# A change to a kernel

A Trainium2 kernel in raw Bass. Each change is traced through the code before it is run; then its result is given, and at the end why.

## The inputs

From the reference program:

~~~python
kernel_name = 'mk_prb_d4_jaxref_r8_629be7'
~~~

The reference program's inputs, by name, type and shape:

~~~text
L0_attn_x: float32 [4, 256, 512]
L0_attn_wq: float32 [512, 512]
L0_attn_wk: float32 [512, 512]
L0_attn_wv: float32 [512, 512]
L0_attn_wo: float32 [512, 512]
L0_ffn_gate_qweight: int32 [64, 1376]
L0_ffn_gate_scales: float32 [4, 1376]
L0_ffn_gate_qzeros: int32 [4, 172]
L0_ffn_gate_g_idx: int32 [512]
L0_ffn_up_qweight: int32 [64, 1376]
L0_ffn_up_scales: float32 [4, 1376]
L0_ffn_up_qzeros: int32 [4, 172]
L0_ffn_up_g_idx: int32 [512]
L0_ffn_down_qweight: int32 [172, 512]
L0_ffn_down_scales: float32 [10, 512]
L0_ffn_down_qzeros: int32 [10, 64]
L0_ffn_down_g_idx: int32 [1376]
L1_attn_w_qkv: float32 [768, 512]
L1_attn_b_qkv: float32 [768]
L1_attn_w_o: float32 [512, 512]
L1_attn_b_o: float32 [512]
L1_ffn_W_gate: float32 [1376, 512]
L1_ffn_W_up: float32 [1376, 512]
L1_ffn_W_down: float32 [512, 1376]
L2_attn_Wq: float32 [512, 4096]
L2_attn_bq: float32 [4096]
L2_attn_Wk: float32 [512, 4096]
L2_attn_bk: float32 [4096]
L2_attn_Wv: float32 [512, 4096]
L2_attn_bv: float32 [4096]
L2_attn_Wo: float32 [4096, 512]
L2_attn_bo: float32 [512]
L2_attn_gq: float32 [4096]
L2_attn_gk: float32 [4096]
L2_ffn_w1: float32 [1376, 512]
L2_ffn_w3: float32 [1376, 512]
L2_ffn_w2: float32 [512, 1376]
L2_ffn_lora_A1: float32 [16, 512]
L2_ffn_lora_B1: float32 [1376, 16]
L2_ffn_lora_A3: float32 [16, 512]
L2_ffn_lora_B3: float32 [1376, 16]
L2_ffn_lora_A2: float32 [16, 1376]
L2_ffn_lora_B2: float32 [512, 16]
L3_attn_wq_w: float32 [512, 512]
L3_attn_wq_b: float32 [512]
L3_attn_wk_w: float32 [16, 512]
L3_attn_wk_b: float32 [16]
L3_attn_wv_w: float32 [16, 512]
L3_attn_wv_b: float32 [16]
L3_attn_wo_w: float32 [512, 512]
L3_attn_wo_b: float32 [512]
L3_ffn_w1: float32 [1792, 512]
L3_ffn_w1_scale: float32 [14, 4]
L3_ffn_w3: float32 [1792, 512]
L3_ffn_w3_scale: float32 [14, 4]
L3_ffn_w2: float32 [512, 1792]
L3_ffn_w2_scale: float32 [4, 14]
~~~

## The kernel

This version passes the check below. Parts that the changes do not touch are left out, as marked.

~~~python
from contextlib import ExitStack
import numpy as np
import concourse.bass as bass
from concourse import mybir
P = 128
BATCH, SEQ, D = 4, 256, 512
TOK = BATCH * SEQ
HALF = 512
NH = TOK // HALF
KT = D // P
SLOTS = 4
HEADS, HD = 32, 16
# ... lines 13 to 43 left out
C_ID, C_MEAN, C_MEAN2 = 0, 128, 256
# ... lines 45 to 51 left out
C_WIDTH = 1568
LORA_PARTS = ((1, 1, 2, 2, 3, 1), (1, 2, 1, 2, 1, 3))
LORA_ROWS = RANK * 6
def constants():
    c = np.zeros((P, C_WIDTH), np.float32)
    c[:, C_ID:C_ID + P] = np.eye(P)
    c[:, C_MEAN:C_MEAN + P] = 1.0 / D
# ... lines 59 to 63 left out
    half = ang[:, np.arange(P) % (HD // 2)].T
# ... lines 65 to 84 left out
        self.sem, self.by = sem, by
# ... lines 86 to 91 left out
    norm = None
    heads = None
def build(nc, t, out):
    ctx = ExitStack()
    with ctx:
# ... lines 97 to 111 left out
        cst = sb("cst", [P, C_WIDTH])
        shift = sb("shift", [P, 1], I32)
        ident = cst[:, C_ID:C_ID + P]
# ... lines 115 to 190 left out
        col_nat = cst[:, C_COS0:C_COS0 + 5 * H2].rearrange("p (n i) -> p n i", n=5)
# ... lines 192 to 240 left out
        banks = ctx.enter_context(nc.psum_tensor("banks", [P, 8, 512], F32))
        bank = [banks[:, i, :] for i in range(8)]
        spread = [banks[:, i:i + 2, :].rearrange("p b (k x c) -> p (b k) x c", k=2, x=2) for i in (0, 6)]
        turn_bank = [bank[0], bank[1]]
        acc = [[bank[2], bank[3]], [bank[4], bank[5]]]
# ... lines 246 to 282 left out
        step_a = sig("step_a", "pe")
        step_b = sig("step_b", "dve")
        step_c = sig("step_c", "act")
        step_d = sig("step_d", "dve")
        step_e = sig("step_e", "act")
# ... lines 288 to 411 left out
        def dve_turn(dve, s, i, j, parts):
# ... lines 413 to 434 left out
            for r, c in parts:
                ins = nc.vector.tensor_tensor(s.tw[r, j % 2, c], s.tw[r, j % 2, c], turn_bank[j % 2][r, c], ALU.add)
# ... lines 437 to 559 left out
        def sp_start(sp):
# ... lines 561 to 563 left out
            get(cst_in, cst[:, 0:C_COS0], t["cst"][:, 0:C_COS0])
            get(cst_in, cst[:, C_IDX:C_WIDTH], t["cst"][:, C_IDX:C_WIDTH])
# ... lines 566 to 569 left out
        def sp_rope_tables(sp):
            sp.dma_start(cst[:, C_COS0:C_IDX], t["cst"][:, C_COS0:C_IDX]).then_inc(rope_in.sem, 16)
# ... lines 572 to 622 left out
        def act_start(act, s):
            act.wait_ge(cst_in.sem, cst_in.count)
            nc.scalar.activation(ident16[:, :], ident, ACT.Copy)
            nc.scalar.activation(mask16[:, :], cst[:, C_MASK:C_MASK + P], ACT.Copy)
# ... lines 627 to 629 left out
                    nc.scalar.activation(xT[:, k, at(half)], bank[X_BANKS[half][k % 2]][:, :], ACT.Copy).then_inc(out_read.sem, 1)
            nc.scalar.activation(ln_spare[:, 0:1], cst[:, C_MEAN:C_MEAN + 1], ACT.Sqrt)
        def dve_start(dve):
            nc.vector.memset(hot_f[:, :], 0.0)
            nc.vector.memset(packed[:, :].bitcast(F32), 0.0).then_inc(cleared.sem, 1)
            nc.vector.memset(eps[:, 0:1], LN_EPS)
            nc.vector.memset(eps[:, 1:2], RMS_EPS)
            nc.vector.memset(hot16[:, :], 0.0).then_inc(hot_done.sem, 1)
            dve.wait_ge(cst_in.sem, cst_in.count)
            dve.wait_ge(tables_in.sem, tables_in.count)
            dve_hots(dve)
            dve_scales(dve, 0)
        def pool_start(pool, norm):
            nc.gpsimd.memset(scale_f[:, :], 0.0).then_inc(cleared.sem, 1)
            nc.gpsimd.memset(table[:, :, :], 0.0).then_inc(table_clear.sem, 1)
            pool.wait_ge(table_clear.sem, 2)
            pool.wait_ge(scales_in.sem, scales_in.count)
            pool_scale_part(pool)
            for half in range(NH):
                for k in range(1, KT):
                    pool_sum(pool, norm, half, k)
            pool.wait_ge(scale_cut.sem, 2)
            pool_scale_part(pool)
        def plan_start():
            s = Stage()
            s.out0, s.x0 = out_read.reserve(KT * NH), x_turned.reserve(KT * NH)
            return s
        def pe_end(pe, s):
            for n in range(TOK // P):
                if n >= 2:
                    pe.wait_ge(out_read.sem, s.out0 + n - 1)
                for k in range(KT):
                    mm = nc.tensor.transpose(turn_bank[n % 2][:, k * P:(k + 1) * P],
                                             xT[:, k, n * P:(n + 1) * P], ident)
                mm.then_inc(step_a.sem, 1)
        def dve_end(dve, s):
            for n in range(TOK // P):
                dve.wait_ge(step_a.sem, s.a0 + n + 1)
                nc.vector.tensor_copy(x_nat[:, n, :], turn_bank[n % 2][:, :]).then_inc(out_read.sem, 1)
        def sp_end(sp, s):
            for n in range(TOK // P):
                sp.wait_ge(out_read.sem, s.out0 + n + 1)
                sp.dma_start(out_rows[:, n, :], x_nat[:, n, :]).then_inc(io.sem, 16)
            sp.wait_ge(io.sem, io.count + 16 * (TOK // P))
        def plan_end():
            s = Stage()
            s.out0, s.a0 = out_read.reserve(TOK // P), step_a.reserve(TOK // P)
            return s
        def plan_norm(src, place, order):
            s = Stage()
# ... lines 680 to 686 stand in the diff
        LN_OPEN = ("mean0", "mean1", "var0", "spread0", "var1", "spread1")
        LN_CLOSE = ("mean0", "var0", "spread0", "mean1", "var1", "spread1")
        TTS = HALF // P
        def ln_turn(s, what, half):
            return s.a0 + s.order.index(f"{what}{half}") + 1
        def pool_sum(pool, s, half, k):
            pool.wait_ge(out_read.sem, s.src + KT * half + k + 1)
            first = xT[:, 0, at(half)]
            if k > 1:
                pool.wait_ge(ln_sums.sem, s.s0 + (KT - 1) * half + k - 1)
                first = s.sum[:, half, :]
            nc.gpsimd.tensor_tensor(s.sum[:, half, :], first, xT[:, k, at(half)], ALU.add).then_inc(ln_sums.sem, 1)
        def pe_mean(pe, s, half):
            pe.wait_ge(ln_sums.sem, s.s0 + (KT - 1) * (half + 1))
            nc.tensor.matmul(acc[1][half][:, :], cst[:, C_MEAN:C_MEAN + P], s.sum[:, half, :], start=True, stop=True)\
              .then_inc(step_a.sem, 1)
        def dve_centre(dve, s, half):
            dve.wait_ge(step_a.sem, ln_turn(s, "mean", half))
            for k in range(KT):
                nc.vector.tensor_tensor(s.cen[:, k, at(half)], xT[:, k, at(half)], acc[1][half][:, :], ALU.subtract)\
                  .then_inc(step_b.sem, 1)
        def act_squares(act, s, half):
            if half:
                act.wait_ge(step_a.sem, ln_turn(s, "var", 0))
# ... lines 711 to 727 stand in the diff
            nc.scalar.activation(ln_rows[:, half, :], acc[1][half][:, 0:TTS], ACT.Sqrt, bias=eps[:, 0:1]).then_inc(step_c.sem, 1)
        def dve_inverse(dve, s, half):
# ... lines 730 to 736 stand in the diff
            mm.then_inc(step_a.sem, 1)
        def dve_scale_x(dve, s, half):
            dve.wait_ge(step_a.sem, ln_turn(s, "spread", half))
            for k in range(KT):
                nc.vector.tensor_tensor(s.cen[:, k, at(half)], s.cen[:, k, at(half)], acc[1][half][:, :], ALU.mult)\
# ... lines 742 to 748 stand in the diff
            nc.vector.tensor_tensor(xn_lo[:, k, at(half)], s.cen[:, k, at(half)], xn_hi[:, k, at(half)].bitcast(F32), ALU.subtract)\
             .then_inc(xn_done[k % 2].sem, 1)
        def dve_low_x(dve, s, half):
            for k in range(KT):
                low_x(dve, s, half, k)
        def pe_xn(pe, s, half, k):
            pe.wait_ge(xn_done[k % 2].sem, s.xn0[k % 2] + KT // 2 * half + k // 2 + 1)
        def pe_close(pe, s, up, work):
            for part in range(2):
                work(0, part)
            pe_mean(pe, s, 0)
            if up.adapters:
                pe_up_delta(pe, up, 2, 2, 1)
            for part in range(2):
                work(1, part)
            for part in range(2):
                work(2, part)
            pe_var(pe, s, 0)
            work(3, 0)
            pe_spread_inv(pe, s, 0)
            work(3, 1)
        def act_close(act, s, up):
            nc.scalar.activation(ln_spare[:, 0:1], eps[:, 0:1], ACT.Sqrt)
            act_hi(act, up, 0, 0, ALL)
            act_squares(act, s, 0)
            act_hi(act, up, 1, 1, ALL)
            act_root(act, s, 0)
            act_hi(act, up, 2, 2, ALL)
            act_high_x(act, s, 0)
        def dve_close(dve, s, up, evacuate):
# ... lines 779 to 785 stand in the diff
            dve_inverse(dve, s, 0)
            dve_turn(dve, up, 2, 2, ALL)
            dve_scale_x(dve, s, 0)
            low_x(dve, s, 0, 0)
            low_x(dve, s, 0, 1)
            evacuate(3)
            low_x(dve, s, 0, 2)
            low_x(dve, s, 0, 3)
            dve_lo(dve, up, 2, 2, ALL)
            dve_turn(dve, up, 3, 3, ALL)
        def pool_close(pool, s):
            for k in range(1, KT):
                pool_sum(pool, s, 0, k)
            for k in range(1, KT - 1):
                pool_sum(pool, s, 1, k)
            pool_sum(pool, s, 1, KT - 1)
        def plan_up(width, mode, dmas, gate, up, h, sgf, tw=None, adapters=False, scales=None):
            nf = -(-width // P)
            s = plan_chunks(2 * nf, mode, dmas, tw, adapters)
            s.nf, s.width, s.gate, s.up, s.h, s.sg, s.hf = nf, width, gate, up, h, sgf[:, 0], sgf[:, 1]
            s.scales, s.behind, s.then = scales, None, None
            s.half00 = half0.reserve(2 * nf)
            s.gate0, s.up0 = gate_read.reserve(2 * nf), up_read.reserve(2 * nf)
            s.hhi0, s.hlo0 = h_hi_done.reserve(2 * nf), h_lo_done.reserve(2 * nf)
            s.rounds, s.tail = nf // 2, nf % 2
            return s
        def up_rounds(eng, s, ahead, work, opening, lead=LEAD, first=0, pair=None, more=0, seam=None):
            def step(i, j, at_h, leads):
                if leads:
                    ahead(i + lead, (j + lead) % SLOTS, at_h + (j + lead) // 2)
                if seam and isinstance(i, int):
                    seam(s.n - i)
                work(i, j, at_h + j // 2)
            def body(it):
                for j in range(SLOTS):
                    step(4 * it + j, j, 2 * it, True)
            if opening:
                for j in range(lead):
                    ahead(j, j % SLOTS, j // 2)
                return
            if pair:
                for i in range(s.n):
                    step(i, i % SLOTS, i // SLOTS * 2, i + lead < s.n)
                    if i % 2:
                        pair(i // 2)
                return
            rounds = s.rounds - (1 if lead <= LEAD else 2)
            loop(eng, first, rounds, body)
            for i in range(4 * rounds, s.n):
                step(i, i % SLOTS, i // 4 * 2, i + lead < s.n + more)
# ... lines 836 to 843 left out
        def turn_loads(w, c0, c1):
            n, kts = w.shape[0] // QUADS, -(-(c1 - c0) // P)
            if n == QUAD and c1 - c0 == w.shape[1]:
# ... lines 847 to 849 left out
            for b in range(QUADS):
                xs = range(c0 // QUAD + b, c1 // QUAD, QUADS)
# ... lines 852 to 882 left out
        def pe_up_half(pe, s, i, half, ks=range(KT)):
            to = acc[i % 2][half]
# ... lines 885 to 891 left out
        def pe_up_half_first(pe, s, i, half):
            to = acc[i % 2][half]
            pe.wait_ge(lo.sem, s.lo0 + i + 1)
            for x, (w, r) in enumerate(((w_hi, xn_hi), (w_lo, xn_hi), (w_hi, xn_lo))):
                for k in range(KT):
                    if x == 0:
                        pe.wait_ge(step_e.sem, s.norm.e0 + KT * half + k + 1)
# ... lines 899 to 931 left out
        def pe_up(pe, s, opening=False, first=0):
            def work(i, j, ft):
# ... lines 934 to 936 left out
                pe_chunk(pe, s, i, j, [P] * KT, xn, acc[j % 2], norm=s.norm if j == 0 and not first else None)
# ... lines 938 to 947 left out
        def act_gate(act, s, half):
            nc.scalar.activation(s.sg[:, half, :], acc[0][half][:, :], ACT.Silu).then_inc(gate_read.sem, 1)
        def act_h(act, s, ft, half):
            nc.scalar.activation(s.h[0][:, bass.ds(ft, 1), at(half)].rearrange("p o c -> p (o c)"),
                                 s.hf[:, half, :], ACT.Copy).then_inc(h_hi_done.sem, 1)
        def act_up_first(act, s):
            act_hi(act, s, 3, 3, ALL)
            act.wait_ge(half0.sem, s.half00 + 1)
            act_gate(act, s, 0)
            nc.scalar.activation(ln_spare[:, 1:2], eps[:, 0:1], ACT.Sqrt)
            act_squares(act, s.norm, 1)
            act.wait_ge(up_read.sem, s.up0 + 1)
            act_h(act, s, 0, 0)
            act_root(act, s.norm, 1)
            act.wait_ge(half0.sem, s.half00 + 3)
            act_gate(act, s, 0)
            act_high_x(act, s.norm, 1)
            act.wait_ge(up_read.sem, s.up0 + 2)
            act_h(act, s, 1, 0)
            act.wait_ge(used.sem, s.used0 + 1)
            act_gate(act, s, 1)
            act_hi(act, s, 4, 0, ALL)
            act.wait_ge(up_read.sem, s.up0 + 3)
            act_h(act, s, 0, 1)
            act_hi(act, s, 5, 1, ALL)
            act.wait_ge(used.sem, s.used0 + 3)
            act_gate(act, s, 1)
            act_hi(act, s, 6, 2, ALL)
            act.wait_ge(up_read.sem, s.up0 + 4)
            act_h(act, s, 1, 1)
        def act_up(act, s, opening=False, first=0, pair=None):
            def work(i, j, ft):
                for half in range(NH):
                    if j % 2 == 0:
                        if half == 0:
                            act.wait_ge(half0.sem, s.half00 + i + 1)
                            act.wait_ge(up_read.sem, s.up0 + 2 * ft)
                        else:
                            act.wait_ge(used.sem, s.used0 + i + 1)
                        act_gate(act, s, half)
                    else:
                        act.wait_ge(up_read.sem, s.up0 + 2 * ft + half + 1)
                        act_h(act, s, ft, half)
            def down_ahead(left):
                if left == 1:
                    act_hi(act, s.then, 0, 0, parts_of(s.then, 0))
            up_rounds(act, s, lambda i, j, ft: act_hi(act, s, i, j, ALL), work, opening, first=first, pair=pair,
                      seam=down_ahead if s.then else seam_act(act, s))
        def dve_gated(dve, s, half):
            nc.vector.tensor_tensor(s.hf[:, half, :], s.sg[:, half, :], acc[1][half][:, :], ALU.mult).then_inc(up_read.sem, 1)
        def dve_up_first(dve, s):
            dve_lo(dve, s, 3, 3, ALL)
            dve_centre(dve, s.norm, 1)
            dve.wait_ge(half0.sem, s.half00 + 2)
# ... lines 1002 to 1008 stand in the diff
            dve_turn(dve, s, 4, 0, ALL)
            dve.wait_ge(half0.sem, s.half00 + 4)
            dve.wait_ge(h_lo_done.sem, s.hlo0 + 1)
            dve.wait_ge(gate_read.sem, s.gate0 + 2)
            dve_gated(dve, s, 0)
            dve_turn(dve, s, 5, 1, ALL)
            dve.wait_ge(used.sem, s.used0 + 2)
            dve.wait_ge(gate_read.sem, s.gate0 + 3)
            dve_gated(dve, s, 1)
            dve_lo(dve, s, 4, 0, ALL)
            dve_turn(dve, s, 6, 2, ALL)
            dve_lo(dve, s, 5, 1, ALL)
            dve_turn(dve, s, 7, 3, ALL)
            dve.wait_ge(used.sem, s.used0 + 4)
            dve.wait_ge(h_lo_done.sem, s.hlo0 + 3)
            dve.wait_ge(gate_read.sem, s.gate0 + 4)
            dve_gated(dve, s, 1)
            dve_lo(dve, s, 6, 2, ALL)
        def dve_up(dve, s, opening=False, first=0, pair=None):
            def ahead(i, j, ft):
                if s.mode == "dequant":
                    dve_dequant(dve, s, i, j, ALL)
                    return
                dve_lo(dve, s, i - 1, (j - 1) % SLOTS, ALL)
                if not isinstance(i, int) or i < s.n:
                    dve_turn(dve, s, i, j, ALL)
            def work(i, j, ft):
                if j % 2 == 0:
                    return
                for half in range(NH):
                    if half == 0:
                        dve.wait_ge(half0.sem, s.half00 + i + 1)
                        dve.wait_ge(h_lo_done.sem, s.hlo0 + 2 * ft)
                    else:
                        dve.wait_ge(used.sem, s.used0 + i + 1)
                    dve.wait_ge(gate_read.sem, s.gate0 + 2 * ft + half + 1)
                    dve_gated(dve, s, half)
            def down_ahead(left):
                if left == 1:
                    dve_unpack(dve, s.then, 0, 0, parts_of(s.then, 0))
                    dve_dequant(dve, s.then, 0, 0, parts_of(s.then, 0))
            up_rounds(dve, s, ahead, work, opening, LEAD if s.tw is None else LEAD_TURN, first, pair, 1,
                      down_ahead if s.then else seam_dve(dve, s))
        def pool_up_scale(pool, s, i, j, ft):
            if s.scales is not None:
                pool_scale(pool, s, i, j, D, s.scales[:, j % 2, bass.ds(ft, 1), :].rearrange("p o k -> p (o k)"))
        def pool_h(pool, s, ft, half):
            o = [x[:, bass.ds(ft, 1), at(half)].rearrange("p o c -> p (o c)") for x in s.h]
            nc.gpsimd.tensor_tensor(o[1], s.hf[:, half, :], o[0].bitcast(F32), ALU.subtract).then_inc(h_lo_done.sem, 1)
# ... lines 1058 to 1097 left out
        def pe_wo_half(pe, s, half, m, ks=range(KT)):
# ... lines 1099 to 1104 left out
            for k in ks:
                r_hi, r_lo = s.rhs(k, half, P)
                for x, (w, r) in enumerate(((w_hi, r_hi), (w_hi, r_lo), (w_lo, r_hi))):
                    mm = nc.tensor.matmul(acc[m % 2][half][:, :], w[:, m, k * P:(k + 1) * P], r, start=k == 0 and x == 0,
# ... lines 1109 to 1111 left out
        def pe_wo(pe, s, norm=None, up=None):
# ... lines 1113 to 1122 left out
        def dve_wo_tile(dve, s, half, m):
            dve.wait_ge((half0, used)[half].sem, (s.half00, s.used0)[half] + m + 1)
            x, a, b = xT[:, m, at(half)], acc[m % 2][half][:, :], s.chunks[m].get("bias")
            if b is None:
                ins = nc.vector.tensor_tensor(x, a, x, ALU.add)
            else:
                ins = nc.vector.scalar_tensor_tensor(x, a, b, x, ALU.add, ALU.add)
            ins.then_inc(out_read.sem, 1)
        def dve_wo(dve, s, norm=None, up=None):
# ... lines 1132 to 1144 left out
        def act_wo(act, s, norm=None, up=None):
# ... lines 1146 to 1149 left out
        def plan_proj(chunks, mode, n_tiles, rhs, engine, up=None, tw=None):
# ... lines 1151 to 1183 left out
        def pe_proj(pe, s, opening=False):
# ... lines 1185 to 1189 left out
            def work(i, j, c):
# ... lines 1191 to 1198 left out
                pe_chunk(pe, s, i, j, c["rows"], lambda k, half: s.rhs(c["k0"] + k, half, c["rows"][k]),
                         acc[c["tile"] % 2], c["first"], c["last"], s.norm if i == 0 else None)
# ... lines 1201 to 1210 left out
        def act_proj(act, s, opening=False):
            def work(i, j, c):
# ... lines 1213 to 1216 left out
                for half in range(NH):
# ... lines 1218 to 1220 left out
                    nc.scalar.activation(dst, acc[c["tile"] % 2][half][0:n, :], ACT.Identity,
# ... lines 1222 to 1228 left out
        def dve_proj(dve, s, opening=False):
# ... lines 1230 to 1237 left out
            def work(i, j, c):
# ... lines 1239 to 1242 left out
                for half in range(NH):
                    sums_ready(dve, s, i, c["tile"], half)
                    x = xT[:, c["tile"], at(half)]
                    a = acc[c["tile"] % 2][half][:, :]
                    if c.get("bias") is None:
                        ins = nc.vector.tensor_tensor(x, a, x, ALU.add)
                    else:
                        ins = nc.vector.scalar_tensor_tensor(x, a, c["bias"], x, ALU.add, ALU.add)
# ... lines 1251 to 1307 left out
        def table_column(n, rows=TABLE_ROWS):
            return cst[0:rows, n:n + 1]
# ... lines 1310 to 1322 left out
        def dve_hots(dve):
# ... lines 1324 to 1328 left out
            nc.vector.tensor_tensor(h, i, n, ALU.add).then_inc(hot_done.sem, 1)
# ... lines 1330 to 1332 left out
            for name, row, groups in TABLES:
                rows, n_in = slice(row, row + 4 * groups), F0 if name == "down" else D
                nc.vector.tensor_scalar(hot16[rows, HOT[name]:HOT[name] + n_in], hot_f[rows, 0:n_in],
                                        cst[rows, C_GROUP:C_GROUP + 1], None, ALU.is_equal).then_inc(hot_done.sem, 1)
# ... lines 1337 to 1340 left out
        def dve_scales(dve, part):
            r = slice(0, TABLE_ROWS)
            dve.wait_ge(scale_done.sem, part + 2)
            nc.vector.scalar_tensor_tensor(scale_f[r, :], table[r, 1, :], table_column((C_PART2, C_PART3)[part]), scale_f[r, :],
                                           ALU.mult, ALU.add).then_inc(scale_cut.sem, 1)
# ... lines 1346 to 1349 left out
        def plan_heads(proj, m, rope):
# ... lines 1351 to 1357 left out
            s.a0, s.b0, s.c0, s.d0 = (x.reserve(s.turned) for x in (step_a, step_b, step_c, step_d))
# ... lines 1359 to 1364 left out
        def pe_heads(pe, proj, i):
# ... lines 1366 to 1369 left out
            for half in range(NH):
# ... lines 1371 to 1374 left out
                for j in range(4):
                    tt = 4 * half + j
                    mm = nc.tensor.transpose(bank[6 + n % 2][:, j * P:(j + 1) * P], x[:, tt * P:(tt + 1) * P], ident)
                mm.then_inc(v_ready.sem, 1)
        def act_heads(act, proj, i):
            s = proj.heads
            if s.split.early[i]:
                if s.rope:
                    act.wait_ge(step_d.sem, s.d0 + max(n for n in range(s.at_once) if s.ropes[n][0] == i) + 1)
# ... lines 1384 to 1411 left out
        def dve_shuffle(dve, proj, n):
# ... lines 1413 to 1416 left out
            if 2 <= n < s.at_once:
                dve.wait_ge(step_d.sem, s.d0 + n - 1)
            nc.vector.stream_shuffle(rot, v, [q ^ s.rope[2] for q in range(32)]).then_inc(step_a.sem, 1)
        def rope_cos(eng, e, s, n):
            v, _ = rope_part(s, n)
            eng.wait_ge(step_a.sem, s.a0 + n + 1)
            e.tensor_tensor(seqs(v), seqs(v), bcast(cst[:, s.rope[0]:s.rope[0] + SEQ], 2), ALU.mult).then_inc(step_c.sem, 1)
        def rope_sin(eng, e, s, n):
            _, rot = rope_part(s, n)
            eng.wait_ge(step_a.sem, s.a0 + n + 1)
            e.tensor_tensor(seqs(rot), seqs(rot), bcast(cst[:, s.rope[1]:s.rope[1] + SEQ], 2), ALU.mult).then_inc(step_b.sem, 1)
        def rope_add(eng, e, s, n):
            v, rot = rope_part(s, n)
            eng.wait_ge(step_b.sem, s.b0 + n + 1)
            eng.wait_ge(step_c.sem, s.c0 + n + 1)
            e.tensor_tensor(v, v, rot, ALU.add).then_inc(step_d.sem, 1)
# ... lines 1433 to 1457 left out
        def act_shift_rows(act, proj):
            s, rows = proj.heads, slice(ROWS, P)
            act.wait_ge(used.sem, proj.used0)
            for h in range(HPC):
                for half in range(NH):
                    ins = nc.scalar.activation(st_ks[rows, h // 2, h % 2, at(half)], cst[rows, 0:HALF], ACT.Identity,
                                               bias=cst[rows, C_NEG + h:C_NEG + h + 1], scale=0.0)
# ... lines 1465 to 1467 left out
        def plan_in0(norm):
# ... lines 1469 to 1472 left out
            s.a0, s.b0, s.c0, s.d0 = (x.reserve(n) for x in (step_a, step_b, step_c, step_d))
# ... lines 1474 to 1487 left out
        def pe_in0(pe, s, up):
# ... lines 1489 to 1491 left out
            def products(n, pairs):
                tile, half = PIECES[n]
                for at_, (k, w, r) in pairs:
                    mm = nc.tensor.matmul(acc[tile % 2][half][:, :], w[:, tile % SLOTS, k * P:(k + 1) * P], r[:, k, at(half)],
# ... lines 1496 to 1507 left out
            def first(n):
# ... lines 1509 to 1511 left out
                for at_, (k, w, r) in order:
                    if at_ < KT:
                        pe.wait_ge(step_e.sem, norm.e0 + KT * half + k + 1)
# ... lines 1515 to 1551 left out
        def act_piece(act, s, n):
# ... lines 1553 to 1558 left out
            nc.scalar.activation(x[:, at(half)], acc[tile % 2][half][:, :], ACT.Copy, scale=HD ** -0.5 if kind == "k" else 1.0)\
              .then_inc(out_read.sem, 1)
        def act_piece_high(act, s, n):
            tile, half = PIECES[n]
            act.wait_ge(step_d.sem, s.d0 + n + 1)
# ... lines 1564 to 1587 left out
            act_high_x(act, norm, 1)
            act_piece(act, s, 3)
            act_piece(act, s, 4)
            high(4)
            act_piece(act, s, 5)
            high(5)
            act_piece(act, s, 6)
            high(6)
            act_zeros(act)
            act_piece(act, s, 7)
            high(7)
            act_piece(act, s, 8)
            act_piece_high(act, s, 0)
            act_piece_high(act, s, 1)
            for n in range(9, 12):
                act_piece(act, s, n)
            act_piece(act, s, 12)
            act_piece(act, s, 13)
            act_hi(act, up, 0, 0, ALL)
            act_piece(act, s, 14)
            act_hi(act, up, 1, 1, ALL)
            act_piece(act, s, 15)
            act_hi(act, up, 2, 2, ALL)
        def piece_parts(n):
            tile, half = PIECES[n]
            return heads0.tiles[tile][2][:, at(half)], rot0[:, n % 2, :]
        def dve_rotate(dve, s, pieces):
            for n in pieces:
                v, rot = piece_parts(n)
                dve.wait_ge(out_read.sem, s.out0 + n + 1)
                if n >= 2:
                    dve.wait_ge(step_d.sem, s.d0 + n - 1)
                nc.vector.stream_shuffle(rot, v, [q ^ HD // 2 for q in range(32)]).then_inc(step_a.sem, 1)
            for n in pieces:
                v, rot = piece_parts(n)
                dve.wait_ge(step_a.sem, s.a0 + n + 1)
                nc.vector.tensor_tensor(seqs(v), seqs(v), bcast(cst[:, C_COS0:C_COS0 + SEQ], 2), ALU.mult).then_inc(step_c.sem, 1)
                nc.vector.tensor_tensor(seqs(rot), seqs(rot), bcast(cst[:, C_SIN0:C_SIN0 + SEQ], 2), ALU.mult)\
                  .then_inc(step_b.sem, 1)
        def dve_add(dve, s, pieces):
            for n in pieces:
                v, rot = piece_parts(n)
                dve.wait_ge(step_b.sem, s.b0 + n + 1)
                dve.wait_ge(step_c.sem, s.c0 + n + 1)
                nc.vector.tensor_tensor(v, v, rot, ALU.add).then_inc(step_d.sem, 1)
        def dve_pieces(dve, s, pieces):
            dve_rotate(dve, s, pieces)
            dve_add(dve, s, pieces)
        def dve_in0(dve, s, up):
            norm = s.norm
# ... lines 1638 to 1644 stand in the diff
            low(2)
# ... lines 1646 to 1652 stand in the diff
            dve_low_x(dve, norm, 1)
            low(4)
            dve_zeros(dve)
            low(5)
            low(6)
            dve_scales(dve, 1)
            dve.wait_ge(rope_in.sem, rope_in.count)
            dve_pieces(dve, s, (0, 1))
            low(7)
            dve_pieces(dve, s, (2, 3))
            dve_pieces(dve, s, (4, 5))
            dve.wait_ge(shift_in.sem, shift_in.count)
            dve_unpack(dve, up, 0, 0, ALL)
            for j in range(LEAD):
                dve_dequant(dve, up, j, j, ALL)
        def pool_in0(pool, s):
            pool.wait_ge(rope_in.sem, rope_in.count)
            pool.wait_ge(scale_cut.sem, 3)
            pool_scale_part(pool)
            piece_low(pool, nc.gpsimd, s, 1)
        N_PIECES = len(PIECES)
        ROTATED = {-3: (0, 1), -2: (2, 3), -1: (4, 5), 0: (6, 7), 1: (8, 9), 2: (10,), 3: (11,), 4: (12,), 5: (13,), 6: (14,), 7: (15,)}
        def rotated(ft, parity=None):
            return [n for n in ROTATED.get(ft, ()) if parity is None or n % 2 == parity]
        def sp_pair(sp, s, ft):
            for n in rotated(ft - 4):
                sp_piece(sp, s, n)
        def act_pair(act, s, ft):
            for n in rotated(ft - 2):
                act_piece_high(act, s, n)
        def dve_pair(dve, s, ft):
            if ft:
                dve_add(dve, s, rotated(ft - 1))
            for n in rotated(ft - 3, 0):
                piece_low(dve, nc.vector, s, n)
            dve_rotate(dve, s, rotated(ft))
        def pool_pair(pool, s, ft):
            for n in rotated(ft - 2, 1):
                piece_low(pool, nc.gpsimd, s, n)
        def plan_v0():
            s = plan_chunks(QC, "turn", 1)
            used.count -= QC
            s.tiles, s.out0 = TOK // P, out_read.count
            s.vr, s.vc = v_ready.reserve(s.tiles), v_copied.reserve(s.tiles)
            s.neg = shift_rows.reserve(1)
            return s
        def sp_v0(sp, s):
            for c in range(QC):
                sp_slot(sp, s, c)
                sp.dma_start(nat[:, c, :], t["L0_attn_wv"][c * P:(c + 1) * P, :]).then_inc(loaded[c].sem, 16)
        def pe_v0(pe, s, opening=False):
# ... lines 1704 to 1711 left out
            for tt in range(s.tiles):
                if tt >= 4:
                    pe.wait_ge(v_copied.sem, s.vc + tt - 3)
                else:
                    pe.wait_ge(out_read.sem, s.out0 - 3 + tt)
                for k in range(KT):
                    for x, (r, w) in enumerate(((xn_hi, w_hi), (xn_lo, w_hi), (xn_hi, w_lo))):
                        mm = nc.tensor.matmul(bank[2 + tt % 4][:, :].rearrange("p (c n) -> p c n", c=QC),
                                              r[:, k, tt * P:(tt + 1) * P], w[:, :, k * P:(k + 1) * P],
                                              start=k == 0 and x == 0, stop=k == KT - 1 and x == 2)
                mm.then_inc(v_ready.sem, 1)
        def act_v0(act, s, opening=False):
# ... lines 1724 to 1728 left out
            for tt in range(s.tiles):
                act.wait_ge(v_ready.sem, s.vr + tt + 1)
                nc.scalar.activation(heads0.val[:, tt, :, :, :].rearrange("p c j (a d) -> p (c j) a d", d=HD)[:, :, 0:3:2, :],
                                     bank[2 + tt % 4][:, :].rearrange("p (n e d) -> p n e d", e=2, d=HD), ACT.Copy)\
                  .then_inc(v_copied.sem, 1)
        def dve_v0(dve, s, opening=False):
# ... lines 1735 to 1741 left out
            for stacks in unit_ks:
                ins = nc.vector.tensor_copy(stacks[rows, :, :, :].rearrange("p j e t -> p (j e) t"),
                                            tail_bcast(cst[rows, C_NEG:C_NEG + HPC], HALF))
# ... lines 1745 to 1784 left out
        def plan_att(m, split):
# ... lines 1786 to 1790 left out
            s.tt, s.tc, s.ot, s.on, s.th, s.tl = (x.reserve(CHUNKS) for x in (
# ... lines 1792 to 1881 left out
        def act_split(act, s, parts):
            for x in parts:
# ... lines 1884 to 1886 left out
                else:
                    high, low, k, i, tile = s.m.split_k[x[1]]
                    ins = nc.scalar.activation(high, k, ACT.Copy, scale=cst[:, C_PAIR + i:C_PAIR + i + 1])
# ... lines 1890 to 1894 left out
        def dve_split(dve, s, parts):
            for x in parts:
                if x in range(s.n):
                    low_split(dve, nc.vector, s, x)
                else:
                    high, low, k, i, tile = s.m.split_k[x[1]]
                    dve.wait_ge(split_hi.sem, s.hi0 + s.order.index(x) + 1)
                    nc.vector.scalar_tensor_tensor(low, k, cst[:, C_PAIR + i:C_PAIR + i + 1], high.bitcast(F32),
# ... lines 1903 to 1907 left out
        def pe_att(pe, s):
# ... lines 1909 to 1936 left out
            def shift(i, part):
# ... lines 1938 to 1947 left out
                nc.tensor.matmul(o.rearrange("p (h q) -> p h q", h=heads)[:, :, 0:P], mask16[:, :], bcast(ident16[:, :], heads),
                                 start=True, stop=False, skip_group_check=True)
                if part < PAIRS:
                    for e in range(2):
                        mm = nc.tensor.matmul(o[:, e * SEQ:(e + 1) * SEQ], keys[:, part, e, 0:P], queries[:, part, :],
                                              start=False, stop=e == 1, skip_group_check=True)
                else:
                    for x in range(4):
                        h = 4 * (part - PAIRS) + x
                        mm = nc.tensor.matmul(o[:, x * P:(x + 1) * P], keys[:, h // 2, h % 2, P:SEQ],
                                              queries[:, h // 2, P:SEQ], start=False, stop=x == 3, skip_group_check=True)
                mm.then_inc(shifted.sem, 1)
            def values(i, kb):
# ... lines 1961 to 1965 left out
                for e in range(2):
                    for pair in range(PAIRS):
# ... lines 1968 to 1973 left out
                        mm = nc.tensor.matmul(o[pair * ST:(pair + 1) * ST, e * SEQ + kb * P:(e + 1) * SEQ], w, p,
                                              start=kb == 0 and e == 0, stop=kb == 1 and e == 1, skip_group_check=True)
                mm.then_inc(pv_done.sem, 1)
            def joint_shift(g, n):
# ... lines 1978 to 1990 left out
                nc.tensor.matmul(o.rearrange("p (c q) -> p c q", c=blocks)[:, :, 0:P], mask16[:, :], bcast(ident16[:, :], blocks),
                                 start=True, stop=False, skip_group_check=True)
                if kb == 0:
                    mm = nc.tensor.matmul(o.rearrange("p (c q) -> p c q", c=JOINT), keys[:, e, :], queries,
                                          start=False, stop=True, skip_group_check=True)
                else:
                    for x in range(2):
                        mm = nc.tensor.matmul(o[:, x * SEQ:(x + 1) * SEQ].rearrange("p (c q) -> p c q", c=JOINT), keys[:, x, :],
                                              queries[:, :, P:SEQ], start=False, stop=x == 1, skip_group_check=True)
                mm.then_inc(shifted.sem, 1)
            def joint_values(g, c, kb):
# ... lines 2002 to 2007 left out
                for e in range(2):
                    for pair in range(PAIRS):
# ... lines 2010 to 2014 left out
                        mm = nc.tensor.matmul(o[pair * ST:(pair + 1) * ST, e * SEQ + kb * P:(e + 1) * SEQ], w, p,
                                              start=kb == 0 and e == 0, stop=kb == 1 and e == 1, skip_group_check=True)
# ... lines 2017 to 2071 left out
        def dve_att(dve, s, wo, turns):
            def top(i, part):
# ... lines 2074 to 2076 left out
                if part == 0 and i >= 2:
                    dve.wait_ge(top_turned.sem, s.tt + i - 1)
# ... lines 2079 to 2174 left out
        def act_att(act, s, wo):
            def shift_queries(i):
                act.wait_ge(top_turned.sem, s.tt + i + 1)
# ... lines 2178 to 2196 left out
            if s.m is heads1:
                n_g = CHUNKS // JOINT
                h = s.split.heads_in
                def late_high(first, last):
                    for c in range(first, last):
                        if h.rope:
                            act.wait_ge(step_d.sem, h.d0 + h.at_once + c + 1)
# ... lines 2204 to 2330 left out
        def pe_qk2(pe, s):
            for i in range(PLAIN):
# ... lines 2333 to 2335 left out
                pe_chunk(pe, s, i, i, [P] * KT, xn, acc[i % 2])
# ... lines 2337 to 2352 left out
            def multiply(to, a, p, b, first, last):
                a_hi, a_lo = weights(a, p)
                for k in range(KH):
                    c = slice(k * P, (k + 1) * P)
                    b_hi, b_lo = tokens(b, k)
                    for x, (w, r) in enumerate(((a_hi, b_hi), (a_hi, b_lo), (a_lo, b_hi))):
                        mm = nc.tensor.matmul(bank[to][:, :], w[:, c], r, start=first and k == 0 and x == 0,
                                              stop=last and k == KH - 1 and x == 2, skip_group_check=True)
# ... lines 2361 to 2390 left out
        def act_qk2(act, s):
            def plain(i):
                for half in range(NH):
# ... lines 2394 to 2399 left out
                    nc.scalar.activation(sq2[:, i, at(half)], acc[i % 2][half][:, :], ACT.Square,
# ... lines 2401 to 2459 left out
        def dve_qk2_ahead(dve, s, i, j, h):
            nc.vector.tensor_scalar(b2s[:, j:j + 1], cols2[:, j % 2, bass.ds(h, 1)], 0.0, None, ALU.add)\
              .then_inc(small.sem, 1)
            dve_lo(dve, s, i, j, ALL)
        def dve_qk2(dve, s):
            def plain(i):
                for half in range(NH):
                    dve.wait_ge(sq_done.sem, s.sq0 + 2 * i + half + 1)
                    nc.vector.tensor_scalar(raw2[:, i, at(half)], acc[i % 2][half][:, :], cols2[:, i % 2, i // 2:i // 2 + 1],
                                            None, ALU.add).then_inc(raw_done[i % 2].sem, 1)
# ... lines 2470 to 2486 left out
            def evacuate(it, p, x, half, to, done, kept):
# ... lines 2488 to 2493 left out
                if kept is None:
                    ins = nc.vector.tensor_scalar(dst, bank[to[p]][:, :], b, None, ALU.add)
                else:
                    dve.wait_ge(mid.sem, s.mid0 + 3 * n + kept + 1)
                    ins = nc.vector.scalar_tensor_tensor(dst, bank[to[p]][:, :], b, mids[:, kept, :], ALU.add, ALU.add)
# ... lines 2499 to 2534 left out
        def pool_token_sums(pool, s):
# ... lines 2536 to 2546 left out
            for n, a, b in ((0, x12, x11), (2, x22, x12)):
# ... lines 2548 to 2551 left out
                for k in ks:
                    op(xs[n][k], xs[n][k], xs_t[n][k], ALU.add)
            settle()
            for n, a, of in ((1, x22, 0), (3, x21, 1)):
# ... lines 2556 to 2558 left out
                for k in ks:
                    op(xs[n][k], xs[n][k], a(1, k), ALU.add)
# ... lines 2561 to 2572 left out
        def pool_qk2(pool, s):
            def sums(it, p):
# ... lines 2575 to 2580 left out
                nc.gpsimd.tensor_tensor(ws[:, p, 0, :], a21, a22, ALU.add).then_inc(ws_pool.sem, 1)
            def plain(i):
                for half in range(NH):
# ... lines 2584 to 2586 left out
                    nc.gpsimd.tensor_tensor(v, v, sq2[:, i, at(half)], ALU.add).then_inc(ssq_done.sem, 1)
            def add(it, p, x):
# ... lines 2589 to 2591 left out
                nc.gpsimd.tensor_tensor(ssq[:, x, :], ssq[:, x, :], sq2[:, 2 * p + x, :], ALU.add).then_inc(ssq_done.sem, 1)
            def body(it):
                for p in range(2):
                    if has_after(it, p):
                        sums(*unit_after(it, p))
                    for x in range(2) if has_before(it, p) else ():
                        add(*unit_before(it, p), x)
# ... lines 2599 to 2604 left out
            add(W_ROUNDS - 1, 1, 0)
            for half in (1, 0):
                pool.wait_ge(sq_done.sem, s.sq0 + PLAIN + 2 * H2 + 1 - half)
                v = ssq[:, 1, at(half)]
                nc.gpsimd.tensor_tensor(v, v, sq2[:, SLOTS - 1, at(half)], ALU.add).then_inc(ssq_done.sem, 1)
        PARTS = [(n, half) for n in range(2) for half in range(NH)]
        TT = HALF // P
        def plan_rms():
            s = Stage()
            s.a0, s.b0, s.c0 = step_a.reserve(2 * len(PARTS)), step_b.reserve(len(PARTS)), step_c.reserve(3)
            s.spread = [bank[0], bank[1], bank[6], bank[7]]
            return s
        def pe_rms(pe, s):
            for n, half in PARTS:
                for tt in range(TT):
                    x = half * HALF + tt * P
                    mm = nc.tensor.matmul(acc[n][half][:, tt:tt + 1], ssq[:, n, x:x + P], cst[:, C_MEAN2:C_MEAN2 + 1],
                                          start=True, stop=True)
                mm.then_inc(step_a.sem, 1)
            for x, (n, half) in enumerate(PARTS):
                if half == 0:
                    pe.wait_ge(step_c.sem, s.c0 + 2 + n)
                for tt in range(TT):
                    v = rms_rows[:, n, TT * half + tt:TT * half + tt + 1].broadcast_to([P, P])
                    mm = nc.tensor.matmul(s.spread[x][:, tt * P:(tt + 1) * P], v, ident, start=True, stop=True)
                mm.then_inc(step_a.sem, 1)
        def act_rms(act, s):
            for x, (n, half) in enumerate(PARTS):
                act.wait_ge(step_a.sem, s.a0 + x + 1)
                nc.scalar.activation(rms_rows[:, n, TT * half:TT * (half + 1)], acc[n][half][:, 0:TT], ACT.Sqrt,
                                     bias=eps[:, 1:2]).then_inc(step_b.sem, 1)
        def act_rms_spread(act, s):
            for x, (n, half) in enumerate(PARTS):
                if n == 1:
                    act.wait_ge(step_a.sem, s.a0 + len(PARTS) + x + 1)
                    nc.scalar.activation(rms[:, n, at(half)], s.spread[x][:, :], ACT.Copy)
        def dve_rms(dve, s):
            for m in range(KT):
                nc.vector.tensor_scalar(xT[:, m, :], xT[:, m, :], bo2[:, m:m + 1], None, ALU.add)
            q, k = rms_rows[:, 0, :], rms_rows[:, 1, :]
            dve.wait_ge(step_b.sem, s.b0 + 2)
            nc.vector.reciprocal(q, q).then_inc(step_c.sem, 1)
            dve.wait_ge(step_c.sem, s.c0 + 1)
            nc.vector.tensor_scalar(q, q, float(1.0 / np.sqrt(HD2)), None, ALU.mult).then_inc(step_c.sem, 1)
            dve.wait_ge(step_b.sem, s.b0 + 4)
            nc.vector.reciprocal(k, k).then_inc(step_c.sem, 1)
        def dve_rms_spread(dve, s):
            for x, (n, half) in enumerate(PARTS):
                if n == 0:
                    dve.wait_ge(step_a.sem, s.a0 + len(PARTS) + x + 1)
# ... lines 2655 to 2691 left out
        def sp_att2(sp, s):
# ... lines 2693 to 2703 left out
            def load_qk(g, e):
# ... lines 2705 to 2709 left out
                if isinstance(q, int) and q == 0:
                    sp.wait_ge(step_a.sem, rms2.a0 + len(PARTS))
# ... lines 2712 to 2729 left out
        def pe_att2(pe, s, norm, up):
# ... lines 2731 to 2743 left out
            def values(g, n):
                i = 8 * g + 4 + n // 2
                part = n % 2
                tt = i % 8 if isinstance(i, int) else (4 + n // 2) % 8
# ... lines 2748 to 2751 left out
                for k in (2 * part, 2 * part + 1):
                    for y, (a, w) in enumerate(((xn_hi, w_hi), (xn_lo, w_hi), (xn_hi, w_lo))):
                        mm = nc.tensor.matmul(bank[3][:, :], a[:, k, tt * P:(tt + 1) * P], w[:, k, :],
# ... lines 2755 to 2810 left out
        def act_att2(act, s, opening=False):
# ... lines 2812 to 2836 left out
            def copy_values(g, n):
                i = 8 * g + 4 + n // 2
                tt = (4 + n // 2) % 8
                act.wait_ge(v_ready.sem, s.vr + i + 1)
                if tt % 4 == 0 and real(i - 8, s.v):
                    act.wait_ge(pv_done.sem, s.pv + 2 * i - 8)
                nc.scalar.activation(val2[:, tt // 4, tt % 4, :], bank[3][:, :], ACT.Copy).then_inc(v_copied.sem, 1)
# ... lines 2844 to 2886 left out
        def dve_att2(dve, s, opening=False, ln=None, up=None):
# ... lines 2888 to 2898 left out
            def low_part(g, n):
# ... lines 2900 to 2902 left out
                nc.vector.scalar_tensor_tensor(o2_lo[:, half, x, v], bank[4 + n % 2][:, 0:SEQ], bv2[:, x:x + 1],
                                               o2_hi[:, half, x, v].bitcast(F32), ALU.add, ALU.subtract)\
# ... lines 2905 to 2919 left out
            def add(g, n):
                half, m = wo_place(2 + n // 2)
                dve.wait_ge(wo_done.sem, s.wd + 8 * g - 6 + n // 2 + 1)
                nc.vector.tensor_tensor(xT[:, m, at(half)], bank[6 + m % 2][:, :], xT[:, m, at(half)], ALU.add)\
# ... lines 2924 to 2930 left out
            def body(g):
                for n in range(GSTEPS):
                    i = GSTEPS * g + n
                    if n == 2 and real(g, GROUPS2):
                        if real(g - 1, GROUPS2):
                            dve.wait_ge(o_lo_done.sem, s.ol + GSTEPS * g)
                        nc.vector.tensor_scalar(bv2[:, :], cols2[:, 2, bass.ds(GRP2 * g, GRP2)], 0.0, None, ALU.add)\
# ... lines 2938 to 2951 left out
                    if n % 2 == 0 and real(8 * g - 6 + n // 2, s.o) and not tail(g, n, 4):
                        add(g, n)
# ... lines 2954 to 2965 left out
            dve_close(dve, ln, up, lambda m: add(GROUPS2, 4 + 2 * m))
# ... lines 2967 to 3008 left out
        def pool_adapter(pool, s, ops=None):
            width = s.to.shape[1]
            v, to = lora_f[s.buf][0:LORA_ROWS, 0:width], s.to[0:LORA_ROWS, :]
            for n in range(s.ops) if ops is None else ops:
# ... lines 3013 to 3019 left out
                mask = cst[0:LORA_ROWS, C_LORA + 2 * s.side + max(part, 0):C_LORA + 2 * s.side + max(part, 0) + 1]
# ... lines 3021 to 3026 left out
                else:
                    nc.gpsimd.tensor_tensor(v, v, to, ALU.add).then_inc(adapter_split.sem, 1)
# ... lines 3029 to 3346 left out
def kernel(**inputs):
# ... lines 3348 to 3351 left out
    cst, shift = constants()
    for name, a in (*inputs.items(), ("cst", cst), ("shift", shift)):
# ... lines 3354 to 3358 left out
~~~

## The check

Each version is built for the chip and then run in the instruction-level simulator with its race detector on. The run must end, and the outputs must be finite and agree with the reference within bounds. A version can fail by a data race, a semaphore race, a deadlock, NaN or inf, wrong values, a read of memory that it has not written, or a refusal by the build. The simulator fills memory that was never written with NaN and refuses most reads of bytes that still belong to an earlier tile.

## Change 1, to the kernel above

~~~diff
--- before.py
+++ after.py
@@ -680,7 +680,7 @@
             s.src, s.order = src, order
             s.cen, s.sq, s.sum = ln_place[place]
             s.a0, s.b0, s.c0, s.d0, s.e0 = (x.reserve(n) for x, n in (
-                (step_a, 3 * NH), (step_b, NH * KT), (step_c, NH * (KT + 1)), (step_d, NH * 2 * KT), (step_e, NH * KT)))
+                (step_a, 3 * NH), (step_b, NH * KT), (step_c, NH * (KT + 1)), (step_d, NH * (KT + 1)), (step_e, NH * KT)))
             s.s0 = ln_sums.reserve(NH * (KT - 1))
             s.xn0 = [x.reserve(KT) for x in xn_done]
             return s
@@ -711,17 +711,13 @@
             for k in range(KT):
                 act.wait_ge(step_b.sem, s.b0 + KT * half + k + 1)
                 nc.scalar.activation(s.sq[:, k, :], s.cen[:, k, at(half)], ACT.Square).then_inc(step_c.sem, 1)
-        def dve_squares(dve, s, half):
-            for k in range(1, KT):
-                dve.wait_ge(step_c.sem, s.c0 + (KT + 1) * half + k + 1)
-                if k > 1:
-                    dve.wait_ge(step_d.sem, s.d0 + 2 * KT * half + k - 1)
-                nc.vector.tensor_tensor(s.sq[:, 0, :], s.sq[:, 0, :], s.sq[:, k, :], ALU.add).then_inc(step_d.sem, 1)
         def pe_var(pe, s, half):
-            pe.wait_ge(step_d.sem, s.d0 + 2 * KT * half + KT - 1)
-            for tt in range(TTS):
-                mm = nc.tensor.matmul(acc[1][half][:, tt:tt + 1], s.sq[:, 0, tt * P:(tt + 1) * P], cst[:, C_MEAN:C_MEAN + 1],
-                                      start=True, stop=True)
+            pe.wait_ge(step_b.sem, s.b0 + KT * (half + 1))
+            for k in range(KT):
+                pe.wait_ge(step_c.sem, s.c0 + (KT + 1) * half + k + 1)
+                for tt in range(TTS):
+                    mm = nc.tensor.matmul(acc[1][half][:, tt:tt + 1], s.sq[:, k, tt * P:(tt + 1) * P], cst[:, C_MEAN:C_MEAN + 1],
+                                          start=k == 0 and tt == 0, stop=k == KT - 1 and tt == TTS - 1, skip_group_check=True)
             mm.then_inc(step_a.sem, 1)
         def act_root(act, s, half):
             act.wait_ge(step_a.sem, ln_turn(s, "var", half))
@@ -730,7 +726,7 @@
             dve.wait_ge(step_c.sem, s.c0 + (KT + 1) * (half + 1))
             nc.vector.reciprocal(ln_rows[:, half, :], ln_rows[:, half, :]).then_inc(step_d.sem, 1)
         def pe_spread_inv(pe, s, half):
-            pe.wait_ge(step_d.sem, s.d0 + 2 * KT * half + KT)
+            pe.wait_ge(step_d.sem, s.d0 + (KT + 1) * half + 1)
             for tt in range(TTS):
                 mm = nc.tensor.matmul(acc[1][half][:, tt * P:(tt + 1) * P], ln_rows[:, half, tt:tt + 1].broadcast_to([P, P]),
                                       ident, start=True, stop=True)
@@ -742,7 +738,7 @@
                   .then_inc(step_d.sem, 1)
         def act_high_x(act, s, half):
             for k in range(KT):
-                act.wait_ge(step_d.sem, s.d0 + 2 * KT * half + KT + k + 1)
+                act.wait_ge(step_d.sem, s.d0 + (KT + 1) * half + k + 2)
                 nc.scalar.activation(xn_hi[:, k, at(half)], s.cen[:, k, at(half)], ACT.Copy).then_inc(step_e.sem, 1)
         def low_x(dve, s, half, k):
             dve.wait_ge(step_e.sem, s.e0 + KT * half + k + 1)
@@ -779,7 +775,6 @@
             evacuate(0)
             dve_centre(dve, s, 0)
             evacuate(1)
-            dve_squares(dve, s, 0)
             dve_lo(dve, up, 0, 0, ALL)
             dve_lo(dve, up, 1, 1, ALL)
             evacuate(2)
@@ -1002,7 +997,6 @@
             dve.wait_ge(h_lo_done.sem, s.hlo0)
             dve.wait_ge(gate_read.sem, s.gate0 + 1)
             dve_gated(dve, s, 0)
-            dve_squares(dve, s.norm, 1)
             dve_inverse(dve, s.norm, 1)
             dve_scale_x(dve, s.norm, 1)
             dve_low_x(dve, s.norm, 1)
@@ -1638,7 +1632,6 @@
             def low(i):
                 dve_lo(dve, s, i, i % SLOTS, ALL)
             dve_centre(dve, norm, 0)
-            dve_squares(dve, norm, 0)
             low(0)
             low(1)
             dve_inverse(dve, norm, 0)
@@ -1646,7 +1639,6 @@
             dve_scale_x(dve, norm, 0)
             dve_low_x(dve, norm, 0)
             dve_centre(dve, norm, 1)
-            dve_squares(dve, norm, 1)
             low(3)
             dve_inverse(dve, norm, 1)
             dve_scale_x(dve, norm, 1)
~~~

### Trace

1. Hunks in order.
- plan_norm: the step_d reservation per norm goes from NH*2*KT = 16 to NH*(KT+1) = 10.
- dve_squares is deleted. pe_var now reads all of s.sq[:, 0..3, :], waits on step_b and step_c, and accumulates into columns 0..3 of acc[1][half] (bank 4 or 5).
- pe_spread_inv: its step_d target becomes d0 + 5*half + 1.
- act_high_x: its step_d target becomes d0 + 5*half + k + 2.
- dve_close, dve_up_first and dve_in0 (twice): the calls of dve_squares go.

2. step_d counts. The remaining printed increments per half are one from `nc.vector.reciprocal(...)` in dve_inverse and four from dve_scale_x.
- Half 0: reciprocal gives d0+1 and scales give d0+2..d0+5.
- Half 1: reciprocal gives d0+6 and scales give d0+7..d0+10.
- pe_spread_inv waits for d0+1 and d0+6. act_high_x waits for d0+2 (k=0), d0+3 (k=1), d0+4 (k=2) and d0+5 (k=3), then d0+7..d0+10.

The last value equals the reservation of 10, so the next user of step_d starts from the right base. A hidden wait built from a norm's d0 with the old 2*KT stride cannot be excluded; none is printed, and the printed PE consumers use `norm.e0`, whose counts stay.

3. step_c counts. act_squares increments once per k and act_root once: c0+1..c0+4 are squares of half 0 and c0+5 is the root; c0+6..c0+9 and c0+10 are half 1. The new wait `s.c0 + (KT + 1) * half + k + 1` gives 1, 2, 3, 4 and then 6, 7, 8, 9. Each names exactly the write of s.sq[:, k, :] that the following four matmuls read. For half 1, k=0 it cannot be met by root 0, which gives only 5.

4. Is the mean in the bank overwritten while VectorE still reads it? pe_mean leaves it in acc[1][half]. dve_centre reads it four times, each with an increment of step_b. pe_var first waits `s.b0 + KT * (half + 1)`: 4 for half 0, 8 for half 1. So all four reads have completed before PE touches bank 4 or 5. This replaces what the old step_d wait gave, and it also covers the bank collision that the Trainium skill's PSUM page warns of. act_root reads the bank after `ln_turn(s, "var", half)`, raised by the last matmul; the TensorE page says matmuls complete in program order.

5. Accumulation bits. Four column groups are interleaved in one bank. The output is 128 partitions by one column, and the moving operand is cst[:, C_MEAN:C_MEAN+1].
- k=0, tt=0: start is True, so the bits of the whole bank over four quadrants are cleared and column 0 is written, its bit set.
- k=0, tt=1..3: start is False and the bits are clear, so each overwrites; the mean left from pe_mean is not added.
- k=1, tt=0: the bit of column 0 is set, so it adds. Likewise tt=1..3.
- k=3, tt=3: the last addition, with stop.

A start at each tt would have lost earlier columns' bits, but the flag is `k == 0 and tt == 0`. This is the idiom that the PSUM page gives for disjoint columns. The column sums equal sum over k and partitions of the square times 1/D, the same quantity as before. Nothing else of PE stands between these matmuls. skip_group_check is passed because of the interleaving.

6. Operands. s.sq[:, k, tt*P:(tt+1)*P] is a 128 by 128 SBUF slice, the same shape as the old s.sq[:, 0, ...]; act_squares writes all k of it. No read of unwritten memory arises.

7. Is s.sq overwritten too early? It has no half index. act_squares(1) starts with `act.wait_ge(step_a.sem, ln_turn(s, "var", 0))`, which now stands for all sixteen matmuls of half 0, slices 1..3 included. With that line the reuse is closed. The removed VectorE writes of slice 0 need no substitute. An aliasing writer in another phase would sit in ln_place, whose lines are left out; old slice 0 was read by PE until the same step_a value.

8. Waits lost with dve_squares. VectorE used to wait for step_c before going on.
- dve_up_first and the half-0/half-1 sequences reach dve_inverse, which waits c0+5 or c0+10. That follows the root, hence var, hence the squares.
- In dve_in0, low(0), low(1) and low(3) come in between, with waits of their own kind inside dve_lo, which is left out.
- ln_rows is written by ACT and then inverted after step_c, as before.

9. PE lost a view of VectorE's progress too. In dve_close the order was evacuate(0), dve_centre, evacuate(1), squares. The old pe_var therefore implied evacuate(1); the new one implies only evacuate(0). After it PE runs work(3, 0), which by the printed `acc[m % 2][half]` (in att2 `bank[6 + m % 2]`) reuses the bank that evacuate(1) reads. Does work carry a wait of its own? Its lines are left out. Yet work(2, 0) stands before pe_var in pe_close and reuses the bank of evacuate(0), with no step_d wait ahead of it, so the routine has to order its reuse itself; the same routine taken with m=3 should do it. This remains a point resting on unseen lines.

10. Deadlock. PE's waits need dve_centre and act_squares, both already ancestors of the old squares. dve_centre needs only the mean. In pe_close ACT runs act_squares(0) before act_root(0), and PE raises var before root needs it. For half 1 in act_up_first the squares precede act_root. The edges are a subset of the old transitive ones, so no cycle is added.

11. Semaphore sharing. Norm phases increment step_b and step_d from VectorE and step_c from ACT. Later, dve_rotate increments step_c from VectorE, in dve_in0 after dve_inverse(1) has waited c0+10. PE's last wait, for c0+9, lies before var1, hence before that root, so no later increment can satisfy it. The first step_d increment now comes later than before, never earlier.

12. Weighing. Counts, bits and the PSUM handover close on printed lines. The riskiest new access is PE reading s.sq[:, k] and writing over the mean, closed by the step_c wait per k and the step_b wait. The residue is the hidden wait in work(3) and any hidden use of the old step_d stride. The forecast is a pass.

Verdict before the run: it passes the check (chance of passing: 88 in 100).

### Result

The version passed the check. It also gave the right result on a Trainium2 chip.

## Why change 1 passed

A near version failed with a data race:

~~~text
PsumBankConflict: PSUM bank conflict (core 0): PE WRITE(banks) and the earlier DVE READ(banks) both use PSUM bank 4, partitions 0-31, and nothing orders them: the earlier instruction is DVE instruction #16 and engine PE is only synchronized with DVE instructions through #13.
Prior Instruction I-15551 : DVE TensorTensor out=[dt.float32@cen2_set+3072:[[4096, 128], [1, 512]]] in=[dt.float32@xT_set+3072:[[4096, 128], [1, 512]], dt.float32@banks_set+2048:[[4096, 128], [1, 512]]] op=AluOpType.subtract  update:S[step_b]++1
[cut]
~~~

From that version to this one:

~~~diff
--- before.py
+++ after.py
@@ -713,4 +713,5 @@
                 nc.scalar.activation(s.sq[:, k, :], s.cen[:, k, at(half)], ACT.Square).then_inc(step_c.sem, 1)
         def pe_var(pe, s, half):
+            pe.wait_ge(step_b.sem, s.b0 + KT * (half + 1))
             for k in range(KT):
                 pe.wait_ge(step_c.sem, s.c0 + (KT + 1) * half + k + 1)
~~~

The weakest place is the handover of `acc[1][half]` from VectorE to TensorE. `dve_centre` reads the mean from that bank four times, once per k, while `pe_var` overwrites columns of it. The deleted `dve_squares` ran after `dve_centre` on the same engine, so the old step_d wait also covered those reads.

The new step_c wait for k=0 covers only square 0 and so, through the step_b wait in `act_squares`, only the first subtraction. `pe.wait_ge(step_b.sem, s.b0 + KT * (half + 1))` demands all four before the first matmul.

The near version lacks that one line. Its message names PSUM bank 4 (half 0) and DVE #16, the subtract at cen2_set+3072, which is k=3; PE was synchronized only through #13, the k=0 subtract. That the PE write is a matmul of `pe_var` is likely; the message does not name it. The PSUM page says a TensorE write and a VectorE read in one bank and quadrant at once collide, so the line matters on the chip as well.

The sums hold because `start=k == 0 and tt == 0` clears the bank's bits once; the page lets later groups on disjoint columns overwrite first and then add.

The trace in hindsight. The forecast was right. Step 4 decided it: it counted four reads against step_b values 4 and 8 and named the bank collision, which is the near version's fault. Step 5 closed the accumulation bits. No step's conclusion is false; step 10 names `pe_close` for ScalarE's order of `act_squares(s, 0)` and `act_root(s, 0)`, which stands in `act_close`.

Step 9 rested on left-out lines: whether `work(3, 0)` orders its own reuse of the bank that `evacuate(1)` reads. The pass shows that the simulator's race detector met no such fault. Step 2's doubt, a hidden wait with the old 2*KT stride, showed no fault in the run either. Step 7 left the place of `s.sq` in `ln_place` open in the same way; no fault appeared there.

To carry over. When a reduction moves from VectorE to TensorE and its semaphore wait goes, check which earlier VectorE reads of the destination PSUM bank that wait also covered, and that a new wait counts all of them, not just the first.
